# A change to a kernel

A Trainium2 kernel in Tile for eight cores. Each change is traced through the code before it is run; then its result is given, and at the end why.

## The inputs

From the reference program:

~~~python
kernel_name = 'mk_conv_attn_hybrid_d2_conv_nchw128_6d66e5'
~~~

The reference program's inputs, by name, type and shape, before any split over the cores:

~~~text
x: bfloat16 [8, 128, 56, 56]
L0_conv_offset_w: bfloat16 [18, 128, 3, 3]
L0_conv_offset_b: bfloat16 [18]
L0_conv_conv_w: bfloat16 [128, 128, 3, 3]
L1_attn_Wq: bfloat16 [128, 128]
L1_attn_Wk: bfloat16 [128, 128]
L1_attn_Wv: bfloat16 [128, 128]
L1_ffn_gate_w: bfloat16 [64, 128]
L1_ffn_gate_b: bfloat16 [64]
L1_ffn_weight1: bfloat16 [64, 129, 512]
L1_ffn_weight2: bfloat16 [64, 513, 128]
~~~

## The kernel

This version passes the check below. Parts that the changes do not touch are left out, as marked.

~~~python
import contextlib
import ml_dtypes
import numpy as np
import concourse.bass as bass
import concourse.tile as tile
from concourse import mybir
from concourse.libnrt import PhysicalAddress, get_dma_mask_from_physical, logical_to_physical_core_id
from concourse.kernels.custom_comms.mesh import tile_mesh_alltoall_device
F32 = mybir.dt.float32
BF16 = mybir.dt.bfloat16
FP16 = mybir.dt.float16
I32 = mybir.dt.int32
AF = mybir.ActivationFunctionType
ALU = mybir.AluOpType
AX = mybir.AxisListType
GROUPS = [list(range(8))]
H = W = 56
T = H * W
NT = 25
PENALTY = 2.0
MAGIC = 12582912.0
OFF_LIM = 1.999
SCORE_LIM = 60.0
CHUNKS = ((0, 4), (4, 12), (12, 19), (19, 26))
NP = 26 * 128
def input_shard_spec():
    eight = ("core_a", "core_b", "hbm")
    return {
        "x": (eight, None, None, None),
        "L1_ffn_weight1": (eight, None, None),
        "L1_ffn_weight2": (eight, None, None),
    }
def tok(i):
    return min(128, T - 128 * i)
def strip_rows(b):
    if b == 0:
        return 0, 8
    if b == 9:
        return 48, 8
    return 5 * b + 3, 5
# ... lines 41 to 99 left out
    half = np.zeros((128, 3, 128), np.float32)
# ... lines 101 to 107 left out
class Tok:
    def __init__(self, n=1):
        self.n, self.t = n, 0.0
    def hit(self, t):
        self.n -= 1
        self.t = max(self.t, t)
class Bank:
    def __init__(self, pool, n, name):
        self.pool, self.name, self.free = pool, name, [0.0] * n
    def take(self, shape, dt):
        self.free.remove(min(self.free))
        return self.pool.tile(shape, dt, name=self.name)
    def give(self, t):
        self.free.append(t)
class Need:
    def __init__(self, eng, t=0.0, toks=(), bank=None, cols=0, rate=1.05, rank=None):
        self.eng, self.t, self.toks, self.bank, self.cols, self.rate, self.rank = eng, t, toks, bank, cols, rate, rank
class Plan:
    def __init__(self):
        self.now = {"pe": 0.0, "act": 0.0, "dve": 0.0, "pool": 0.0}
        self.tasks = []
        self.at, self.eng = 0.0, None
    def spawn(self, rank, gen):
        self.tasks.append([rank, None, gen])
        self.step(self.tasks[-1])
    def step(self, task):
        try:
            task[1] = next(task[2])
            if task[1].rank is not None:
                task[0] = task[1].rank
        except StopIteration:
            self.tasks.remove(task)
    def use(self, dur):
        self.now[self.eng] = self.at + dur
        return self.at + dur
    def evac(self, cols, rate=1.05):
        return self.use(ACT_FIX + cols * ACT_COL if self.eng == "act" else DVE_FIX + cols * rate / 1000)
# ... lines 145 to 160 left out
    def run(self):
        while self.tasks:
            best = None
            for task in self.tasks:
                c = self.start(task[1])
                if c is not None and (best is None or (c[0], task[0]) < best[0]):
                    best = ((c[0], task[0]), c[1], task)
            assert best is not None, "plan is stuck"
            (self.at, _), self.eng, task = best
            self.step(task)
LAT = 0.2
ACT_FIX, ACT_COL, DVE_FIX = 0.12, 0.00072, 0.07
PE_COL = 0.000515
PT_BUFS = 8
def kernel(tc, ins, outs):
# ... lines 176 to 179 left out
    with contextlib.ExitStack() as st:
# ... lines 181 to 183 left out
        x_sb = keep.tile([128, T], BF16, name="x_sb")
# ... lines 185 to 187 left out
        def load(name, shape, dt, src, pool=const, eng=None):
            t = pool.tile(shape, dt, name=name)
            (eng or nc.sync).dma_start(out=t[:], in_=src)
            return t
        grp = load("grp", [128, 128], F32, tabs["grp"][:, :])
        ident = load("ident", [128, 128], BF16, tabs["eye"][:, :])
        ow = load("ow", [18, 128, 9], BF16, ins["L0_conv_offset_w"].rearrange("o c y x -> o c (y x)"))
        valid = const.tile([128, NP], BF16, name="valid")
# ... lines 196 to 198 left out
        bcs = const.tile([128, 36], BF16, name="bcs")
# ... lines 200 to 212 left out
        gb = const.tile([128, 1], BF16, name="gb")
# ... lines 214 to 216 left out
        b1r = const.tile([32, 128], BF16, name="b1r")
        for e in range(8):
            nc.sync.dma_start(out=b1r[4 * e:4 * e + 4, :], in_=ins["L1_ffn_weight1"][e, 128, :].rearrange("(k p) -> k p", p=128))
        half = load("half", [128, 3, 128], F32, tabs["half"][:, :, :])
        epsc = const.tile([128, 1], F32, name="epsc")
        nc.vector.memset(epsc[:], 1e-5)
        cwT = const.tile([128, 9, 128], BF16, name="cwT")
        amat = const.tile([128, 128], BF16, name="amat")
        wvx = const.tile([128, 129], BF16, name="wvx")
        gwT = const.tile([128, 128], BF16, name="gwT")
        wsp = const.tile([128, 9, 36], BF16, name="wsp")
        gbf = const.tile([128, 1], F32, name="gbf")
        onesf = const.tile([128, 1], F32, name="onesf")
        nc.vector.memset(onesf[:], 1.0)
        gst = keep.tile([128, 6], F32, name="gst")
        flagv = keep.tile([128, 2], F32, name="flagv")
        badm = keep.tile([128, 8], BF16, name="badm")
        nc.gpsimd.memset(badm[:], 0.0)
        bade = keep.tile([128, 8, 8], BF16, name="bade")
        bads = keep.tile([1, 1], F32, name="bads")
        bad = keep.tile([1, 1], I32, name="bad")
        t1 = keep.tile([128, NT, 128], F32, name="t1")
        that = keep.tile([128, NT, 129], BF16, name="that")
        nc.vector.memset(that[:, :, 128:129], 1.0)
        thatT = keep.tile([128, T], BF16, name="thatT")
        qT = keep.tile([128, T], BF16, name="qT")
        t2b = keep.tile([128, NT, 128], BF16, name="t2b")
        h2 = keep.tile([128, NT, 128], BF16, name="h2")
        L = keep.tile([128, 1600], F32, name="L")
        cand = keep.tile([128, 4, 8], F32, name="cand")
        nc.vector.memset(cand[:], -3.0e38)
        plan = Plan()
        def copy_ev(dst, src, relu=False):
            if plan.eng == "act":
                if relu:
                    nc.scalar.activation(dst, src, AF.Relu)
                else:
                    nc.scalar.copy(dst, src)
            elif relu:
                nc.vector.tensor_scalar(dst, src, 0.0, None, ALU.max)
            else:
                nc.vector.tensor_copy(dst, src)
        def layer_norm(srcs, dsts, times, pool):
            k, m = len(srcs), srcs[0].shape[0]
            bst = pool.tile([128, 4, 6], F32, name="bst")
            bmv = pool.tile([128, 4, 2], F32, name="bmv")
            rs = pool.tile([128, 4], F32, name="rs")
# ... lines 264 to 282 left out
            return t
        def project(xo_tile, bank, pool, i0, i1, toks, gate, done):
            n_full = sum(tok(i) for i in range(i0, i1))
            p = None
# ... lines 287 to 319 left out
            t = plan.evac(n_full) + LAT
            bank.give(t)
            done.hit(t)
        def finish(j, po, t_po, po_bank, wk_p, stq, bank, gate, done):
            q0, nq, nk = 512 * j, min(512, T - 512 * j), min(4 * (j + 1), NT)
            yield Need("ev", t_po + LAT, gate, cols=nq)
            osb = wk_p.tile([128, 512], BF16, name="osb")
            copy_ev(osb[:, 0:nq], po[:, 0:nq])
            t_o = plan.evac(nq) + LAT
            po_bank.give(t_o)
            its = list(range(4 * j, nk))
            rd = stq.tile([128, 4], F32, name="rd")
            times = []
            for part in (its[0:2], its[2:4]):
                if not part:
                    continue
                m = tok(part[0])
                yield Need("pe", t_o, (), bank)
                pm = bank.take([128, 512], F32)
                for z, i in enumerate(part):
                    nc.tensor.matmul(pm[0:m, 129 * z:129 * z + 129], osb[:, 128 * (i - 4 * j):128 * (i - 4 * j) + m], wvx[:])
                t = plan.use(0.09 * len(part))
                z0, zn = part[0] - 4 * j, len(part)
                for z, i in enumerate(part):
                    yield Need("dve", t + LAT)
                    if z == 0:
                        nc.vector.reciprocal(rd[0:m, z0:z0 + zn], pm[0:m, 0:129 * zn].rearrange("p (z c) -> p z c", c=129)[:, :, 128])
                        plan.use(0.08)
                        plan.at = plan.now["dve"]
                    nc.vector.scalar_tensor_tensor(t2b[0:m, i, :], pm[0:m, 129 * z:129 * z + 128], rd[0:m, z0 + z:z0 + z + 1], t1[0:m, i, :], ALU.mult, ALU.add)
                    times.append(plan.use(0.26))
                bank.give(times[-1] + LAT)
            t = yield from layer_norm([t2b[0:tok(i), i, :] for i in its], [h2[0:tok(i), i, :] for i in its], times, stq)
            yield Need("pe", t + LAT, (), bank)
            pt = bank.take([128, 1024], BF16)
            for i in its:
                m = tok(i)
                nc.tensor.transpose(pt[:, 128 * (i - 4 * j):128 * (i - 4 * j) + m], h2[0:m, i, :], ident[0:m, 0:m])
            t = plan.use(0.27)
            yield Need("ev", t + LAT, cols=nq, rate=0.56)
            hT = wk_p.tile([128, 512], BF16, name="hT")
            copy_ev(hT[:, 0:nq], pt[:, 0:nq])
            t = plan.evac(nq, 0.56) + LAT
            bank.give(t)
            yield Need("pe", t, (), bank)
            pl = bank.take([128, 512], F32)
            h, g = 64 * (j % 2), j // 2
            nc.tensor.matmul(pl[:, 0:nq], gwT[:], hT[:, 0:nq])
            t = plan.use(0.28)
            yield Need("act", t + LAT)
            lj = L[h:h + 64, 512 * g:512 * g + nq]
            nc.scalar.activation(lj, pl[h:h + 64, 0:nq], AF.Identity, bias=gbf[h:h + 64, :])
            t = plan.evac(nq) + LAT
            bank.give(t)
            yield Need("dve", t)
            nc.vector.max(cand[h:h + 64, g, :], lj)
            done.hit(plan.use(0.6))
        with contextlib.ExitStack() as cs:
# ... lines 378 to 387 left out
            xpad = cp.tile([128, 3472], BF16, name="xpad")
# ... lines 389 to 392 left out
            F = cp.tile([128, 26, 96], FP16, name="F")
            nc.gpsimd.memset(F[:], 0.0)
            xim = x_sb.rearrange("c (h w) -> c h w", h=56)
            stats = cp.tile([128, 7, 6], F32, name="stats")
            for i in range(7):
                nc.vector.bn_stats(stats[:, i, :], x_sb[:, 448 * i:448 * (i + 1)])
            mv = cp.tile([128, 2], F32, name="mv")
            nc.vector.bn_aggr(mv[:], stats[:])
            ex = cp.tile([128, 2], F32, name="ex")
            nc.vector.scalar_tensor_tensor(ex[:, 1:2], mv[:, 0:1], mv[:, 0:1], mv[:, 1:2], ALU.mult, ALU.add)
            nc.vector.tensor_copy(ex[:, 0:1], mv[:, 0:1])
            pg = ps_s.tile([128, 512], F32, name="s")
# ... lines 405 to 412 left out
            po = ps_s.tile([128, 1024], BF16, name="s")
            for n in range(9):
                nc.tensor.transpose(po[:, 18 * n:18 * n + 18], ow[:, :, n], ident[0:18, 0:18])
            wr = cp.tile([128, 9, 18], F32, name="wr")
# ... lines 417 to 421 left out
            mb = cp.tile([128, 9], F32, name="mb")
            nc.vector.tensor_copy(mb[:], gst[:, 0:1].to_broadcast([128, 9]))
            pb = ps_s.tile([128, 512], F32, name="s")
            nc.tensor.matmul(pb[0:9, 0:162], mb[:], wr.rearrange("c n o -> c (n o)"))
            bt = cp.tile([9, 9, 18], F32, name="bt")
            nc.vector.scalar_tensor_tensor(bt.rearrange("a n o -> a (n o)"), pb[0:9, 0:162], -1.0, bmask.rearrange("a n o -> a (n o)"), ALU.mult, ALU.mult)
            bs = cp.tile([9, 18], F32, name="bs")
# ... lines 429 to 431 left out
            S_, O = Bank(ps_s, 7, "s"), Bank(ps_o, 1, "o")
            B = M = S_
            PT = Bank(ap_, PT_BUFS, "pT")
            def evacuate(bank, t, pairs, toks, rate=1.05, relu=False, give=True):
                for dst, src, cols in pairs:
                    yield Need("ev", t + LAT, cols=cols, rate=rate)
                    copy_ev(dst, src, relu)
                    te = plan.evac(cols, rate) + LAT
                if give:
                    bank.give(te)
                for k in toks:
                    k.hit(te)
# ... lines 444 to 452 left out
            pool0 = Tok()
            quad = [Tok() for q in range(7)]
            setup_done = [Tok() for i in range(2)]
            fin_done = [Tok() for j in range(7)]
            conv_read = [Tok(min(7, NT - 7 * k)) for k in range(4)]
            xws, Ss, xgs = {}, {}, {}
            def windows(b):
                dep = [tokXH[b - 2]] if b >= 2 else []
                yield Need("pool", 0.0, dep + ([pool0] if b >= 2 else []), rank=b - 0.6)
                xh = cw2.tile([128, 10, 11, 11], BF16, name="xh")
                src = xim[:, 5 * b:5 * b + 11, 0:11]
                src = bass.AP(tensor=src.tensor, offset=src.offset, ap=[src.ap[0], [5, 10], [56, 11], [1, 11]])
                nc.gpsimd.tensor_scalar(xh[:], src, rstd, gst[:, 5:6], ALU.mult, ALU.add)
                t = plan.use(1.32) + LAT
                for k in (0, 5):
                    yield Need("pe", t, [sampled[b - 3]] if b >= 3 else [], S_, rank=b - 0.6)
                    if k == 0:
                        xws[b] = xw_p.tile([128, 10, 128], BF16, name="xw")
                    pw = S_.take([128, 1024], BF16)
                    for i in range(5):
                        nc.tensor.transpose(pw[0:121, 128 * i:128 * i + 128], xh[:, k + i].rearrange("c h w -> c (h w)"), ident[:])
                    te = plan.use(0.34)
                    if k == 5:
                        tokXH[b].hit(te)
                    plan.spawn(0, evacuate(S_, te, [(xws[b][0:121, k:k + 5, :].rearrange("p k c -> p (k c)"), pw[0:121, 0:640], 640)], [tokW[b]], rate=0.56))
            def f32t(name, k):
                return cp.tile([128, 26, k], F32, name=name)
            def f16t(name, k):
                return cp.tile([128, 26, k], FP16, name=name)
            P, R, D_, FR = f32t("P", 18), f32t("R", 18), f32t("Dd", 18), f32t("FR", 18)
            fe, nw1, nw2, pk = f32t("fe", 9), f32t("nw1", 9), f32t("nw2", 9), f32t("pk", 9)
            NAB = f16t("NAB", 18)
            u, nh, nv, t4, sq1, sq2, nk_, nd = (f16t(nm, 9) for nm in ("u", "nh", "nv", "t4", "sq1", "sq2", "nk", "nd"))
            ft = cp.tile([128, NP], FP16, name="ft")
            OF = R
# ... lines 488 to 511 left out
                def row(k):
                    return Fr[:, s, :, :, k]
                def v4(ap):
                    return ap.rearrange("p t (g j) -> p t g j", g=3)
# ... lines 516 to 520 left out
                def vop(key, dur, f, *after):
                    yield Need("dve", max([tt + LAT] + [done_t[k] for k in after]), rank=R0)
                    f()
                    done_t[key] = plan.use(dur) + 0.1
                def gop(key, f, *after):
                    yield Need("pool", max([tt + LAT] + [done_t[k] + 0.05 for k in after]), rank=R0)
                    f()
                    done_t[key] = plan.use(gt) + 0.1
# ... lines 529 to 531 left out
                yield from vop("D", big, lambda: v.tensor_tensor(D_[:, s], P[:, s], R[:, s], ALU.subtract), "R")
# ... lines 533 to 579 left out
            def xo_parts(r0, rn):
                parts = []
                r = r0
                while r < r0 + rn:
                    k = r // 16
                    e = min(r0 + rn, 16 * (k + 1))
                    if k not in xgs:
                        xgs[k] = xg_p.tile([128, 9, 896], BF16, name="xg")
                    parts.append((xgs[k].rearrange("c n (h w) -> c n h w", w=56), r - 16 * k, r - r0, e - r))
                    r = e
                return parts
            def generate(b):
# ... lines 592 to 597 left out
                S = None
                for n in range(9):
                    yield Need("pe", 0.0, dep, B, rank=b - 0.7 + n / 10)
                    if S is None:
                        S = Ss[b] = cw2.tile([128, 9, 448], BF16, name="S")
# ... lines 603 to 606 left out
            def sample(b):
# ... lines 608 to 614 left out
                Sv = None
                def one(bx, cols, c0, n0, n1, dst):
                    nc.tensor.matmul(dst, xws[b][0:121, bx, :], Sv[:, n0:n1, :, c0:c0 + cols])
                units = []
# ... lines 619 to 637 left out
            def xo_tile(i, n):
                return xgs[i // 7][:, n, 128 * (i % 7):128 * (i % 7) + tok(i)]
            def conv_toks(i):
                row = (128 * i + tok(i) - 1) // 56
                return [tokX[b] for b in nstrip if strip_rows(b)[0] <= row and (b >= 9 or strip_rows(b)[0] + strip_rows(b)[1] > 128 * i // 56 - 1)] + [setup_done[0]]
            def pieces(q):
                gate = [quad[q - 2]] if q >= 2 else []
                i0, i1 = 4 * q, min(4 * q + 4, NT)
                g = project(xo_tile, M, st_p, i0, i1, conv_toks, gate, quad[q])
                k = 0
                for need in g:
                    yield need
                    if k < i1 - i0:
                        conv_read[(i0 + k) // 7].hit(plan.at + 0.68)
                    k += 1
            def attend(j):
                q0, nq = 512 * j, min(512, T - 512 * j)
                units = []
                offd = list(range(4 * j))
                per = 1 if nq == 512 else 8
                for a in range(0, len(offd), per):
                    units.append([(64 * z, i, 0, min(nq, 512), False) for z, i in enumerate(offd[a:a + per])])
                if nq == 512:
                    units.append([(0, 4 * j, 0, 512, True)])
                    units.append([(0, 4 * j + 1, 128, 384, True), (384, 4 * j + 3, 384, 128, True)])
                    units.append([(0, 4 * j + 2, 256, 256, True)])
                else:
                    units.append([(0, 24, 0, 64, True)])
                total = sum(len(g) for g in units)
                box = {"cnt": 0, "po": None, "first": units[0]}
                for k, g in enumerate(units):
                    yield Need("pe", 0.0, [quad[j], quad[j - 1] if j else quad[j]], B)
                    s_ps = B.take([128, 512], F32)
                    for col, i, qo, w, diag in g:
                        m = tok(i)
                        nc.tensor.matmul(s_ps[0:m, col:col + w], thatT[:, 128 * i:128 * i + m], qT[:, q0 + qo:q0 + qo + w])
                    te = plan.use(sum(z[3] * PE_COL for z in g))
                    chain_e.append(Tok())
                    chain_v.append(Tok())
                    plan.spawn(ATT, weigh(j, g, s_ps, te, box, total, len(chain_e) - 1))
            chain_e, chain_v = [Tok(0)], [Tok(0)]
            def weigh(j, g, s_ps, t, box, total, u):
                rows = tok(g[0][1])
                wide = max(z[0] + z[3] for z in g)
                yield Need("act", t + LAT, [chain_e[u - 1]], PT)
                pT = PT.take([128, 512], BF16)
                nc.scalar.activation(pT[0:rows, 0:wide], s_ps[0:rows, 0:wide], AF.Exp)
                t = plan.evac(wide) + LAT
                B.give(t)
                chain_e[u].hit(0.0)
                for col, i, qo, w, diag in g:
                    if diag:
                        yield Need("pool", t)
                        m = tok(i)
                        wd = min(128, w, m)
                        nc.gpsimd.tensor_tensor(pT[0:m, col:col + wd], pT[0:m, col:col + wd], m01[0:m, 0:wd], ALU.mult)
                        t = plan.use(0.3) + LAT
                yield Need("pe", t, [chain_v[u - 1]], O if g is box["first"] else None)
                if box["po"] is None:
                    box["po"] = O.take([128, 512], F32)
                po = box["po"]
                for col, i, qo, w, diag in g:
                    nc.tensor.matmul(po[:, qo:qo + w], that[0:tok(i), i, 1:129], pT[0:tok(i), col:col + w], start=(box["cnt"] == 0), stop=(box["cnt"] == total - 1))
                    box["cnt"] += 1
                t = plan.use(sum(z[3] * PE_COL for z in g))
                PT.give(t + LAT)
                chain_v[u].hit(0.0)
                if box["cnt"] == total:
                    k = ORDER.index(j)
                    plan.spawn(FIN, finish(j, po, t, O, fin, st_f, S_, [fin_done[ORDER[k - 2]]] if k >= 2 else [], fin_done[j]))
            def setup_late():
# ... lines 709 to 728 left out
                wvf = cp.tile([128, 1], F32, name="wvf")
                nc.gpsimd.tensor_copy(wvf[:], wv[:, 0:1])
                wvd = cp.tile([128, 128], BF16, name="wvd")
# ... lines 732 to 747 left out
                a8 = cp.tile([128, 128], F32, name="a8")
# ... lines 749 to 754 left out
                a8b = cp.tile([128, 128], F32, name="a8b")
# ... lines 756 to 768 left out
            def flag():
                fm = cp.tile([128, 1], F32, name="fm")
                yield Need("dve", 0.0, [*tokO, setup_done[1]])
                nc.vector.tensor_reduce(flagv[:, 0:1], OF[:], axis=AX.XY, op=ALU.max, apply_absolute_value=True)
                nc.vector.tensor_scalar(fm[:], flagv[:, 0:1], OFF_LIM, None, ALU.is_lt)
                t = plan.use(0.65)
                yield Need("pe", t + LAT, [], S_)
                pz = S_.take([128, 512], F32)
                nc.tensor.matmul(pz[0:1, 0:1], fm[:], onesf[:], start=True, stop=True)
                nc.tensor.matmul(pz[0:1, 1:2], flagv[:, 1:2], onesf[:], start=True, stop=True)
                t = plan.use(0.1)
                yield Need("dve", t + LAT)
                fl = cp.tile([1, 3], F32, name="fl")
                nc.vector.tensor_scalar(fl[:, 0:1], pz[0:1, 0:1], 127.5, None, ALU.is_gt)
                nc.vector.tensor_scalar(fl[:, 1:2], pz[0:1, 1:2], 1.0, None, ALU.is_lt)
                nc.vector.tensor_tensor(fl[:, 2:3], fl[:, 0:1], fl[:, 1:2], ALU.mult)
                nc.vector.tensor_scalar(badm[0:1, 0:1], fl[:, 2:3], -1.0, 1.0, ALU.mult, ALU.add)
                S_.give(plan.use(0.35) + LAT)
            def chain(*gens):
                for g in gens:
                    yield from g
            FIN, ATT, PROJ = 20, 40, 30
            FEAT = [-9.0] + [min(b for b in nstrip if (sum(strip_rows(b)) * 58 - 1) // 128 >= a) - 2.5 for a, e in CHUNKS[1:]]
            ORDER = (0, 1, 2, 3, 4, 5, 6)
            for c, (a, b) in enumerate(CHUNKS):
                tokF[c].n = len(range(a, b, 8))
            with tc.manual_schedule(engines={mybir.EngineType.PE, mybir.EngineType.Activation, mybir.EngineType.DVE, mybir.EngineType.Pool}):
                plan.spawn(0, chain(*(features(c) for c in range(len(CHUNKS)))))
# ... lines 797 to 801 left out
                for q in range(7):
                    plan.spawn(PROJ + q / 10, pieces(q))
                plan.spawn(ATT + 1, chain(*(attend(j) for j in ORDER)))
                plan.run()
                print("PLAN", plan.now, [(round(x.t,1)) for x in tokX], [round(x.t,1) for x in quad], [round(x.t,1) for x in fin_done])
        def slow_conv():
            with contextlib.ExitStack() as cs:
                sp = cs.enter_context(tc.sbuf_pool(name="sp", bufs=1))
                sp2 = cs.enter_context(tc.sbuf_pool(name="sp2", bufs=2))
                dp = cs.enter_context(tc.tile_pool(name="dp", bufs=1, space=bass.MemoryType.DRAM))
                ps = cs.enter_context(tc.psum_pool(name="ps_slow", bufs=2))
                xo = sp.tile([128, 9, T], BF16, name="xo_s")
                table = dp.tile([3600, 128], BF16, name="table")
                with contextlib.ExitStack() as c2:
                    q1 = c2.enter_context(tc.sbuf_pool(name="q1", bufs=1))
                    zt = q1.tile([120, 3840], BF16, name="zt")
                    nc.vector.memset(zt[:], 0.0)
                    nc.sync.dma_start(out=table[:, :].rearrange("(p a) c -> p (a c)", p=120), in_=zt[:])
                    xn = q1.tile([128, T], BF16, name="xn")
                    nc.vector.tensor_scalar(xn[:], x_sb[:], gst[:, 4:5], gst[:, 5:6], ALU.mult, ALU.add)
                    xr = q1.tile([56, 56, 128], BF16, name="xr")
                    for y in range(56):
                        pt = ps.tile([128, 1024], BF16, name="pt")
# ... lines 825 to 829 left out
                with contextlib.ExitStack() as c2:
                    q1 = c2.enter_context(tc.sbuf_pool(name="q2", bufs=1))
                    ci = q1.tile([128, 26, 9, 3], I32, name="ci")
                    cw_ = q1.tile([128, 26, 9, 3], F32, name="cw_")
                    with contextlib.ExitStack() as c3:
                        q3 = c3.enter_context(tc.sbuf_pool(name="q3", bufs=1))
                        xpad = q3.tile([128, 3472], BF16, name="xpad_s")
                        nc.vector.memset(xpad[:], 0.0)
                        nc.vector.tensor_copy(xpad[:, 0:3364].rearrange("c (h w) -> c h w", h=58)[:, 1:57, 1:57], x_sb.rearrange("c (h w) -> c h w", h=56))
                        orgt = q3.tile([128, 26, 18], BF16, name="orgt")
                        nc.sync.dma_start(out=orgt[:], in_=tabs["org"][:, :, :])
                        P, Q, Gt = (q3.tile([128, 26, 18], F32, name=nm) for nm in ("Ps", "Qs", "Gs"))
                        for t in range(26):
                            po = ps.tile([128, 512], F32, name="pc")
# ... lines 844 to 868 left out
                    for n in range(9):
                        xt = q1.tile([128, 3328], BF16, name="xt")
                        for t in range(26):
                            acc = sp2.tile([128, 128], F32, name="acc")
                            for k in range(3):
                                gk = sp2.tile([128, 128], BF16, name="gk%d" % k)
# ... lines 875 to 879 left out
                            ab = sp2.tile([128, 128], BF16, name="ab")
                            nc.vector.tensor_copy(ab[:], acc[:])
                            pt = ps.tile([128, 1024], BF16, name="pt")
# ... lines 883 to 889 left out
        def slow_attention():
            with contextlib.ExitStack() as cs:
                sp = cs.enter_context(tc.sbuf_pool(name="sa", bufs=2))
                stq = cs.enter_context(tc.sbuf_pool(name="stqs", bufs=2))
                ps = cs.enter_context(tc.psum_pool(name="ps_sa", bufs=2))
                ps_o = cs.enter_context(tc.psum_pool(name="ps_sao", bufs=1))
                ps_m = cs.enter_context(tc.psum_pool(name="ps_sam", bufs=2))
                for j in range(7):
                    po = ps_o.tile([128, 512], F32, name="po")
                    for i in range(4 * j, min(4 * j + 4, NT)):
                        m = tok(i)
                        n = 128 * i + m
                        sc = sp.tile([128, T], F32, name="sc")
                        for a in range(0, n, 512):
                            w = min(512, n - a)
                            pz = ps.tile([128, 512], F32, name="pz")
                            nc.tensor.matmul(pz[0:m, 0:w], qT[:, 128 * i:n], thatT[:, a:a + w])
                            nc.vector.tensor_copy(sc[0:m, a:a + w], pz[0:m, 0:w])
                        pz = ps.tile([128, 1024], BF16, name="pz")
                        nc.tensor.transpose(pz[0:m, 0:m], mneg[0:m, 0:m], ident[0:m, 0:m])
                        nc.vector.tensor_tensor(sc[0:m, 128 * i:n], sc[0:m, 128 * i:n], pz[0:m, 0:m], ALU.add)
                        mx = stq.tile([128, 1], F32, name="mx")
                        nc.vector.tensor_reduce(mx[0:m, :], sc[0:m, 0:n], axis=AX.X, op=ALU.max)
                        nc.vector.tensor_scalar(mx[0:m, :], mx[0:m, :], -1.0, None, ALU.mult)
                        pb = sp.tile([128, T], BF16, name="pb")
                        nc.scalar.activation(pb[0:m, 0:n], sc[0:m, 0:n], AF.Exp, bias=mx[0:m, :])
                        for k in range(i + 1):
                            w = tok(k)
                            pz = ps.tile([128, 1024], BF16, name="pz")
                            nc.tensor.transpose(pz[0:w, 0:m], pb[0:m, 128 * k:128 * k + w], ident[0:m, 0:m])
                            pk = sp.tile([128, 128], BF16, name="pk")
                            nc.vector.tensor_copy(pk[0:w, 0:m], pz[0:w, 0:m])
                            nc.tensor.matmul(po[:, 128 * (i - 4 * j):128 * (i - 4 * j) + m], that[0:w, k, 1:129], pk[0:w, 0:m], start=(k == 0), stop=(k == i))
                    plan.spawn(0, finish(j, po, 0.0, Bank(ps_o, 0, "po"), sp, stq, Bank(ps_m, 2, "m"), [], Tok()))
                    plan.run()
        def experts(stream=None):
            with contextlib.ExitStack() as lt:
                late = lt.enter_context(tc.sbuf_pool(name="late", bufs=1))
                w1 = late.tile([128, 8, 512], BF16, name="w1")
                nc.sync.dma_start(out=w1[:], in_=ins["L1_ffn_weight1"][:, 0:128, :].rearrange("e d h -> d e h"))
                w2 = late.tile([128, 8, 4, 128], BF16, name="w2")
                for e in range(8):
                    nc.sync.dma_start(out=w2[:, e], in_=ins["L1_ffn_weight2"][e, 0:512, :].rearrange("(k p) o -> p k o", p=128))
                D = late.tile([128, 1600], BF16, name="D")
                pooled = late.tile([128, 64], BF16, name="pooled")
                recv1 = late.tile([128, 8, 8], BF16, name="recv1")
                send2 = late.tile([128, 8, 8], BF16, name="send2")
                recv2 = late.tile([128, 8, 8], BF16, name="recv2")
                outT = late.tile([128, T], BF16, name="outT")
                gath = late.tile([128, 8, T], BF16, name="gath")
                with contextlib.ExitStack() as cs:
# ... lines 941 to 946 left out
                    ones64 = fp.tile([64, 128], F32, name="ones64")
                    nc.gpsimd.memset(ones64[:], 1.0)
                    pc = ps_3.tile([128, 512], F32, name="w")
                    for h in range(2):
                        nc.tensor.matmul(pc[:, 32 * h:32 * h + 32], half[:, h, :], cand.rearrange("p g k -> p (g k)"))
                    ca = fp.tile([128, 4, 2, 8], F32, name="ca")
                    nc.vector.tensor_copy(ca.rearrange("p g h k -> p h g k"), pc[:, 0:64].rearrange("p (h g k) -> p h g k", h=2, g=4))
                    caf = ca.rearrange("p g h k -> p (g h k)")
                    top8 = fp.tile([128, 8], F32, name="top8")
                    nc.vector.max(top8[:], caf)
                    nmax = fp.tile([128, 1], F32, name="nmax")
                    nc.vector.tensor_scalar(nmax[:], top8[:, 0:1], -1.0, None, ALU.mult)
                    pr = fp.tile([128, 1600], BF16, name="pr")
                    zs = fp.tile([128, 2], F32, name="zs")
                    nc.gpsimd.memset(zs[:], 0.0)
                    nc.scalar.activation(pr[:, 0:1536], L[:, 0:1536], AF.Exp, bias=nmax[:], accum_out=zs[:, 0:1])
                    nc.scalar.activation(pr[0:64, 1536:1600], L[0:64, 1536:1600], AF.Exp, bias=nmax[0:64, :], accum_out=zs[0:64, 1:2])
                    car = fp.tile([128, 4, 2, 8], F32, name="car")
                    nc.vector.match_replace(car.rearrange("p g h k -> p (g h k)"), top8[:], caf, -3.0e38)
                    nc.vector.tensor_scalar(car[:], car[:], -1.0e38, 3.0e38, ALU.is_gt, ALU.mult)
                    lst = fp.tile([128, 4, 8], F32, name="lst")
                    for h in range(2):
                        hs = slice(64 * h, 64 * h + 64)
                        nc.vector.tensor_tensor(lst[hs], car[hs, :, h, :], ca[hs, :, h, :], ALU.add)
                    pp = ps_1.tile([128, 64], F32, name="pp")
                    first = True
                    for g in range(4):
                        hp, w = (128, 512) if g < 3 else (64, 64)
                        gs = slice(512 * g, 512 * g + w)
                        Lr = fp2.tile([128, 512], F32, name="Lr")
                        nc.vector.match_replace(Lr[0:hp, 0:w], lst[0:hp, g, :], L[0:hp, gs], -3.0e38)
                        nc.vector.scalar_tensor_tensor(D[0:hp, gs], Lr[0:hp, 0:w], -1.0e38, pr[0:hp, gs], ALU.is_lt, ALU.mult)
                        pd = ps_2.tile([128, 512], F32, name="w")
                        m = min(128, w)
                        nt = w // m
                        for t in range(nt):
                            nc.tensor.matmul(pd[0:m, 128 * t:128 * t + hp], D[0:hp, 512 * g + 128 * t:512 * g + 128 * t + m], ident[0:hp, 0:hp])
                        dT = fp2.tile([128, 4, 128], BF16, name="dT")
# ... lines 985 to 990 left out
                    pz = ps_3.tile([128, 512], F32, name="w")
                    nc.tensor.matmul(pz[:, 0:2], half[:, 2, :], zs[:])
                    Zs = fp.tile([128, 1], F32, name="Zs")
                    nc.vector.tensor_reduce(Zs[:], pz[:, 0:2], axis=AX.X, op=ALU.add)
                    rz = fp.tile([128, 1], F32, name="rz")
                    nc.vector.reciprocal(rz[:], Zs[:])
                    dg = fp.tile([128, 64], F32, name="dg")
                    nc.vector.tensor_scalar(dg[0:64, :], half[0:64, 0, 0:64], rz[0:64, :], None, ALU.mult)
                    pzb = ps_3.tile([128, 512], F32, name="w")
                    nc.tensor.matmul(pzb[:, 0:64], ones64[0:64, :], dg[0:64, :])
                    rzb = fp.tile([128, 64], F32, name="rzb")
# ... lines 1002 to 1004 left out
                    ph = ps_2.tile([128, 32, 8], F32, name="w")
# ... lines 1006 to 1009 left out
                    hg = fp.tile([128, 32, 8], BF16, name="hg")
                    nc.scalar.activation(hg[:], ph[:], AF.Gelu)
                    py = ps_2.tile([128, 8, 8], F32, name="w")
# ... lines 1013 to 1018 left out
                    pz = ps_2.tile([128, 512], F32, name="w")
                    for h in range(2):
                        nc.tensor.matmul(pz[64 * h:64 * h + 64, 0:128], recv2.rearrange("p r e -> p (r e)"), ident[:])
                    oe = fp.tile([128, 128], BF16, name="oe")
                    nc.vector.tensor_scalar(oe[:], pz[:, 0:128], rz[:], None, ALU.mult)
                    for j in range(7):
                        a, b = 4 * j, min(4 * j + 4, NT)
                        w = min(512, T - 512 * j)
                        pf = ps_f.tile([128, 512], F32, name="pf")
# ... lines 1028 to 1032 left out
                        if j % 2:
                            nc.scalar.copy(outT[:, 512 * j:512 * j + w], pf[:, 0:w])
                        else:
                            nc.vector.tensor_copy(outT[:, 512 * j:512 * j + w], pf[:, 0:w])
                    gather_out(tc, nc, out, outT, gath, pid, stream)
        with tc.collective(replica_groups=GROUPS, shared_outs=[bade[:]], sems=1) as cc:
            (recv,) = cc.sems
            cc.remote_dma_broadcast_einops(bade[:], badm[:], remote_sem=recv, repeat="R p f -> S p R f")
            cc.wait_inc(recv, 16, acquire=[bade[:]])
        nc.gpsimd.tensor_tensor(bade[0:1, 0:4, 0], bade[0:1, 0:4, 0], bade[0:1, 4:8, 0], ALU.add)
        nc.gpsimd.tensor_tensor(bade[0:1, 0:2, 0], bade[0:1, 0:2, 0], bade[0:1, 2:4, 0], ALU.add)
        nc.gpsimd.tensor_tensor(bads[:], bade[0:1, 0:1, 0], bade[0:1, 1:2, 0], ALU.add)
        nc.gpsimd.tensor_scalar(bad[:], bads[:], 1.0, None, ALU.min)
        experts()
        badv = nc.values_load(bad[0:1, 0:1], min_val=0, max_val=1)
        with tc.If(badv != 0, preferred_fallthrough_block=False):
            slow_conv()
            slow_attention()
            experts("again")
CUTS = (0, 512, 1024, 1536, 2048, 2560, T)
def gather_out(tc, nc, out, outT, gath, pid, stream):
    outv = out.rearrange("b c h w -> c b (h w)")
    cuts = list(zip(CUTS[:-1], CUTS[1:]))
    with tc.collective(replica_groups=GROUPS, shared_outs=[gath[:]], sems=len(cuts), stream=stream) as cc:
        for arm in tc.SwitchCoreId([mybir.EngineType.Pool], n=512):
            rank = arm.logical % 8
            root = logical_to_physical_core_id(arm.logical - rank, arm.node_id_4 & 1, trn_type="TRN2")
            if rank == 0:
                cc.wait_entry_barrier(synchronizes=[gath[:]])
                inc = 0
                for r in range(1, 8):
                    ph = logical_to_physical_core_id(arm.logical + r, arm.node_id_4 & 1, trn_type="TRN2")
                    inc += bin(get_dma_mask_from_physical(ph, root)).count("1")
                for sem, (a, b) in zip(cc.sems, cuts):
                    cc.wait_inc(sem, inc, acquire=[gath[:, :, a:b]])
            else:
                mask = get_dma_mask_from_physical(arm.pa.phys, root)
                for sem, (a, b) in zip(cc.sems, cuts):
                    cc.remote_dma(gath[:, rank, a:b], outT[:, a:b], remote_sem=sem, pid=PhysicalAddress.from_phys(root).pnc, routing_id=arm.pa.rid, dma_engine_mask=mask)
    with tc.If(pid == 0):
        for a, b in cuts:
            nc.sync.dma_start(out=outv[:, 0, a:b], in_=outT[:, a:b])
        for a, b in cuts:
            nc.sync.dma_start(out=outv[:, 1:8, a:b], in_=gath[:, 1:8, a:b])
~~~

## The check

Each version is built for the chip and then run in the instruction-level simulator with its race detector on. The run must end, and the outputs must be finite and agree with the reference within bounds. A version can fail by a data race, a semaphore race, a deadlock, NaN or inf, wrong values, a read of memory that it has not written, or a refusal by the build. The simulator fills memory that was never written with NaN and refuses most reads of bytes that still belong to an earlier tile. Tile gives a tile its slot at its first write; tiles of one tag take their slots in the order in which the code first writes them, while other ready work may be reordered; a deadlock over slots is found when the kernel is built.

## Change 1, to the kernel above

~~~diff
--- before.py
+++ after.py
@@ -320,14 +320,14 @@
             t = plan.evac(n_full) + LAT
             bank.give(t)
             done.hit(t)
-        def finish(j, po, t_po, po_bank, wk_p, stq, bank, gate, done):
-            q0, nq, nk = 512 * j, min(512, T - 512 * j), min(4 * (j + 1), NT)
+        def finish(i0, i1, po, t_po, po_bank, wk_p, stq, bank, gate, done):
+            nq = sum(tok(i) for i in range(i0, i1))
             yield Need("ev", t_po + LAT, gate, cols=nq)
             osb = wk_p.tile([128, 512], BF16, name="osb")
             copy_ev(osb[:, 0:nq], po[:, 0:nq])
             t_o = plan.evac(nq) + LAT
             po_bank.give(t_o)
-            its = list(range(4 * j, nk))
+            its = list(range(i0, i1))
             rd = stq.tile([128, 4], F32, name="rd")
             times = []
             for part in (its[0:2], its[2:4]):
@@ -337,9 +337,9 @@
                 yield Need("pe", t_o, (), bank)
                 pm = bank.take([128, 512], F32)
                 for z, i in enumerate(part):
-                    nc.tensor.matmul(pm[0:m, 129 * z:129 * z + 129], osb[:, 128 * (i - 4 * j):128 * (i - 4 * j) + m], wvx[:])
+                    nc.tensor.matmul(pm[0:m, 129 * z:129 * z + 129], osb[:, 128 * (i - i0):128 * (i - i0) + m], wvx[:])
                 t = plan.use(0.09 * len(part))
-                z0, zn = part[0] - 4 * j, len(part)
+                z0, zn = part[0] - i0, len(part)
                 for z, i in enumerate(part):
                     yield Need("dve", t + LAT)
                     if z == 0:
@@ -354,7 +354,7 @@
             pt = bank.take([128, 1024], BF16)
             for i in its:
                 m = tok(i)
-                nc.tensor.transpose(pt[:, 128 * (i - 4 * j):128 * (i - 4 * j) + m], h2[0:m, i, :], ident[0:m, 0:m])
+                nc.tensor.transpose(pt[:, 128 * (i - i0):128 * (i - i0) + m], h2[0:m, i, :], ident[0:m, 0:m])
             t = plan.use(0.27)
             yield Need("ev", t + LAT, cols=nq, rate=0.56)
             hT = wk_p.tile([128, 512], BF16, name="hT")
@@ -363,17 +363,19 @@
             bank.give(t)
             yield Need("pe", t, (), bank)
             pl = bank.take([128, 512], F32)
+            j, c0 = i0 // 4, 128 * (i0 % 4)
             h, g = 64 * (j % 2), j // 2
             nc.tensor.matmul(pl[:, 0:nq], gwT[:], hT[:, 0:nq])
-            t = plan.use(0.28)
+            t = plan.use(nq * PE_COL + 0.02)
             yield Need("act", t + LAT)
-            lj = L[h:h + 64, 512 * g:512 * g + nq]
-            nc.scalar.activation(lj, pl[h:h + 64, 0:nq], AF.Identity, bias=gbf[h:h + 64, :])
+            nc.scalar.activation(L[h:h + 64, 512 * g + c0:512 * g + c0 + nq], pl[h:h + 64, 0:nq], AF.Identity, bias=gbf[h:h + 64, :])
             t = plan.evac(nq) + LAT
             bank.give(t)
-            yield Need("dve", t)
-            nc.vector.max(cand[h:h + 64, g, :], lj)
-            done.hit(plan.use(0.6))
+            if i1 % 4 == 0 or i1 == NT:
+                yield Need("dve", t)
+                nc.vector.max(cand[h:h + 64, g, :], L[h:h + 64, 512 * g:512 * g + c0 + nq])
+                t = plan.use(0.6)
+            done.hit(t)
         with contextlib.ExitStack() as cs:
             cp = cs.enter_context(tc.sbuf_pool(name="cp", bufs=1))
             cw2 = cs.enter_context(tc.sbuf_pool(name="cw2", bufs=2))
@@ -453,7 +455,8 @@
             pool0 = Tok()
             quad = [Tok() for q in range(7)]
             setup_done = [Tok() for i in range(2)]
-            fin_done = [Tok() for j in range(7)]
+            BLOCKS = [(0, 4), (4, 8), (8, 12), (12, 16), (16, 20), (20, 22), (24, 25), (22, 24)]
+            fin_done = [Tok() for x in BLOCKS]
             conv_read = [Tok(min(7, NT - 7 * k)) for k in range(4)]
             xws, Ss, xgs = {}, {}, {}
             def windows(b):
@@ -650,23 +653,25 @@
                     if k < i1 - i0:
                         conv_read[(i0 + k) // 7].hit(plan.at + 0.68)
                     k += 1
-            def attend(j):
-                q0, nq = 512 * j, min(512, T - 512 * j)
+            def attend(x):
+                i0, i1 = BLOCKS[x]
+                q0, nq = 128 * i0, sum(tok(i) for i in range(i0, i1))
                 units = []
-                offd = list(range(4 * j))
-                per = 1 if nq == 512 else 8
-                for a in range(0, len(offd), per):
-                    units.append([(64 * z, i, 0, min(nq, 512), False) for z, i in enumerate(offd[a:a + per])])
-                if nq == 512:
-                    units.append([(0, 4 * j, 0, 512, True)])
-                    units.append([(0, 4 * j + 1, 128, 384, True), (384, 4 * j + 3, 384, 128, True)])
-                    units.append([(0, 4 * j + 2, 256, 256, True)])
+                if i1 - i0 == 4:
+                    units.append([(0, i0, 0, 512, True)])
+                    units.append([(0, i0 + 1, 128, 384, True), (384, i0 + 3, 384, 128, True)])
+                    units.append([(0, i0 + 2, 256, 256, True)])
+                elif i1 - i0 == 2:
+                    units.append([(0, i0, 0, 256, True), (256, i0 + 1, 128, 128, True)])
                 else:
-                    units.append([(0, 24, 0, 64, True)])
+                    units.append([(0, i0, 0, nq, True)])
+                per = 512 // nq
+                for a in range(0, i0, per):
+                    units.append([(nq * z, i, 0, nq, False) for z, i in enumerate(range(a, min(a + per, i0)))])
                 total = sum(len(g) for g in units)
                 box = {"cnt": 0, "po": None, "first": units[0]}
                 for k, g in enumerate(units):
-                    yield Need("pe", 0.0, [quad[j], quad[j - 1] if j else quad[j]], B)
+                    yield Need("pe", 0.0, [quad[q] for q in range((i1 - 1) // 4 + 1)], B)
                     s_ps = B.take([128, 512], F32)
                     for col, i, qo, w, diag in g:
                         m = tok(i)
@@ -674,9 +679,9 @@
                     te = plan.use(sum(z[3] * PE_COL for z in g))
                     chain_e.append(Tok())
                     chain_v.append(Tok())
-                    plan.spawn(ATT, weigh(j, g, s_ps, te, box, total, len(chain_e) - 1))
+                    plan.spawn(ATT, weigh(x, g, s_ps, te, box, total, len(chain_e) - 1))
             chain_e, chain_v = [Tok(0)], [Tok(0)]
-            def weigh(j, g, s_ps, t, box, total, u):
+            def weigh(x, g, s_ps, t, box, total, u):
                 rows = tok(g[0][1])
                 wide = max(z[0] + z[3] for z in g)
                 yield Need("act", t + LAT, [chain_e[u - 1]], PT)
@@ -703,8 +708,7 @@
                 PT.give(t + LAT)
                 chain_v[u].hit(0.0)
                 if box["cnt"] == total:
-                    k = ORDER.index(j)
-                    plan.spawn(FIN, finish(j, po, t, O, fin, st_f, S_, [fin_done[ORDER[k - 2]]] if k >= 2 else [], fin_done[j]))
+                    plan.spawn(FIN, finish(*BLOCKS[x], po, t, O, fin, st_f, S_, [fin_done[x - 2]] if x >= 2 else [], fin_done[x]))
             def setup_late():
                 for k in (0, 5):
                     nn = range(k, min(k + 5, 9))
@@ -789,7 +793,6 @@
                     yield from g
             FIN, ATT, PROJ = 20, 40, 30
             FEAT = [-9.0] + [min(b for b in nstrip if (sum(strip_rows(b)) * 58 - 1) // 128 >= a) - 2.5 for a, e in CHUNKS[1:]]
-            ORDER = (0, 1, 2, 3, 4, 5, 6)
             for c, (a, b) in enumerate(CHUNKS):
                 tokF[c].n = len(range(a, b, 8))
             with tc.manual_schedule(engines={mybir.EngineType.PE, mybir.EngineType.Activation, mybir.EngineType.DVE, mybir.EngineType.Pool}):
@@ -801,7 +804,7 @@
                 plan.spawn(7.2, flag())
                 for q in range(7):
                     plan.spawn(PROJ + q / 10, pieces(q))
-                plan.spawn(ATT + 1, chain(*(attend(j) for j in ORDER)))
+                plan.spawn(ATT + 1, chain(*(attend(x) for x in range(len(BLOCKS)))))
                 plan.run()
                 print("PLAN", plan.now, [(round(x.t,1)) for x in tokX], [round(x.t,1) for x in quad], [round(x.t,1) for x in fin_done])
         def slow_conv():
@@ -920,9 +923,9 @@
                             pk = sp.tile([128, 128], BF16, name="pk")
                             nc.vector.tensor_copy(pk[0:w, 0:m], pz[0:w, 0:m])
                             nc.tensor.matmul(po[:, 128 * (i - 4 * j):128 * (i - 4 * j) + m], that[0:w, k, 1:129], pk[0:w, 0:m], start=(k == 0), stop=(k == i))
-                    plan.spawn(0, finish(j, po, 0.0, Bank(ps_o, 0, "po"), sp, stq, Bank(ps_m, 2, "m"), [], Tok()))
+                    plan.spawn(0, finish(4 * j, min(4 * j + 4, NT), po, 0.0, Bank(ps_o, 0, "po"), sp, stq, Bank(ps_m, 2, "m"), [], Tok()))
                     plan.run()
-        def experts(stream=None):
+        def experts(exact, stream=None):
             with contextlib.ExitStack() as lt:
                 late = lt.enter_context(tc.sbuf_pool(name="late", bufs=1))
                 w1 = late.tile([128, 8, 512], BF16, name="w1")
@@ -961,21 +964,25 @@
                     nc.gpsimd.memset(zs[:], 0.0)
                     nc.scalar.activation(pr[:, 0:1536], L[:, 0:1536], AF.Exp, bias=nmax[:], accum_out=zs[:, 0:1])
                     nc.scalar.activation(pr[0:64, 1536:1600], L[0:64, 1536:1600], AF.Exp, bias=nmax[0:64, :], accum_out=zs[0:64, 1:2])
-                    car = fp.tile([128, 4, 2, 8], F32, name="car")
-                    nc.vector.match_replace(car.rearrange("p g h k -> p (g h k)"), top8[:], caf, -3.0e38)
-                    nc.vector.tensor_scalar(car[:], car[:], -1.0e38, 3.0e38, ALU.is_gt, ALU.mult)
-                    lst = fp.tile([128, 4, 8], F32, name="lst")
-                    for h in range(2):
-                        hs = slice(64 * h, 64 * h + 64)
-                        nc.vector.tensor_tensor(lst[hs], car[hs, :, h, :], ca[hs, :, h, :], ALU.add)
+                    if exact:
+                        car = fp.tile([128, 4, 2, 8], F32, name="car")
+                        nc.vector.match_replace(car.rearrange("p g h k -> p (g h k)"), top8[:], caf, -3.0e38)
+                        nc.vector.tensor_scalar(car[:], car[:], -1.0e38, 3.0e38, ALU.is_gt, ALU.mult)
+                        lst = fp.tile([128, 4, 8], F32, name="lst")
+                        for h in range(2):
+                            hs = slice(64 * h, 64 * h + 64)
+                            nc.vector.tensor_tensor(lst[hs], car[hs, :, h, :], ca[hs, :, h, :], ALU.add)
                     pp = ps_1.tile([128, 64], F32, name="pp")
                     first = True
                     for g in range(4):
                         hp, w = (128, 512) if g < 3 else (64, 64)
                         gs = slice(512 * g, 512 * g + w)
-                        Lr = fp2.tile([128, 512], F32, name="Lr")
-                        nc.vector.match_replace(Lr[0:hp, 0:w], lst[0:hp, g, :], L[0:hp, gs], -3.0e38)
-                        nc.vector.scalar_tensor_tensor(D[0:hp, gs], Lr[0:hp, 0:w], -1.0e38, pr[0:hp, gs], ALU.is_lt, ALU.mult)
+                        if exact:
+                            Lr = fp2.tile([128, 512], F32, name="Lr")
+                            nc.vector.match_replace(Lr[0:hp, 0:w], lst[0:hp, g, :], L[0:hp, gs], -3.0e38)
+                            nc.vector.scalar_tensor_tensor(D[0:hp, gs], Lr[0:hp, 0:w], -1.0e38, pr[0:hp, gs], ALU.is_lt, ALU.mult)
+                        else:
+                            nc.vector.scalar_tensor_tensor(D[0:hp, gs], L[0:hp, gs], top8[0:hp, 7:8], pr[0:hp, gs], ALU.is_ge, ALU.mult)
                         pd = ps_2.tile([128, 512], F32, name="w")
                         m = min(128, w)
                         nt = w // m
@@ -1034,21 +1041,37 @@
                             nc.scalar.copy(outT[:, 512 * j:512 * j + w], pf[:, 0:w])
                         else:
                             nc.vector.tensor_copy(outT[:, 512 * j:512 * j + w], pf[:, 0:w])
+                    if not exact:
+                        cnt = fp.tile([128, 4], F32, name="cnt")
+                        nc.gpsimd.memset(cnt[:], 0.0)
+                        junk = fp.tile([128, 512], BF16, name="junk")
+                        for g in range(4):
+                            hp, w = (128, 512) if g < 3 else (64, 64)
+                            nc.vector.tensor_scalar(junk[0:hp, 0:w], L[0:hp, 512 * g:512 * g + w], top8[0:hp, 7:8], None, ALU.is_ge, ALU.add, accum_out=cnt[0:hp, g:g + 1])
+                        pk = ps_3.tile([128, 512], F32, name="w")
+                        nc.tensor.matmul(pk[:, 0:4], half[:, 2, :], cnt[:])
+                        cs1 = fp.tile([128, 2], F32, name="cs1")
+                        nc.vector.tensor_reduce(cs1[:, 0:1], pk[:, 0:4], axis=AX.X, op=ALU.add)
+                        nc.vector.tensor_scalar(cs1[:, 1:2], cs1[:, 0:1], 8.0, None, ALU.is_equal)
+                        pk = ps_3.tile([128, 512], F32, name="w")
+                        nc.tensor.matmul(pk[0:1, 0:1], cs1[:, 1:2], onesf[:])
+                        nc.vector.tensor_scalar(badm[0:1, 1:2], pk[0:1, 0:1], 127.5, None, ALU.is_lt)
                     gather_out(tc, nc, out, outT, gath, pid, stream)
+        experts(False)
         with tc.collective(replica_groups=GROUPS, shared_outs=[bade[:]], sems=1) as cc:
             (recv,) = cc.sems
             cc.remote_dma_broadcast_einops(bade[:], badm[:], remote_sem=recv, repeat="R p f -> S p R f")
             cc.wait_inc(recv, 16, acquire=[bade[:]])
-        nc.gpsimd.tensor_tensor(bade[0:1, 0:4, 0], bade[0:1, 0:4, 0], bade[0:1, 4:8, 0], ALU.add)
-        nc.gpsimd.tensor_tensor(bade[0:1, 0:2, 0], bade[0:1, 0:2, 0], bade[0:1, 2:4, 0], ALU.add)
-        nc.gpsimd.tensor_tensor(bads[:], bade[0:1, 0:1, 0], bade[0:1, 1:2, 0], ALU.add)
+        nc.gpsimd.tensor_tensor(bade[0:1, 0:4, 0:2], bade[0:1, 0:4, 0:2], bade[0:1, 4:8, 0:2], ALU.add)
+        nc.gpsimd.tensor_tensor(bade[0:1, 0:2, 0:2], bade[0:1, 0:2, 0:2], bade[0:1, 2:4, 0:2], ALU.add)
+        nc.gpsimd.tensor_tensor(bade[0:1, 0:1, 0:2], bade[0:1, 0:1, 0:2], bade[0:1, 1:2, 0:2], ALU.add)
+        nc.gpsimd.tensor_tensor(bads[:], bade[0:1, 0, 0:1], bade[0:1, 0, 1:2], ALU.add)
         nc.gpsimd.tensor_scalar(bad[:], bads[:], 1.0, None, ALU.min)
-        experts()
         badv = nc.values_load(bad[0:1, 0:1], min_val=0, max_val=1)
         with tc.If(badv != 0, preferred_fallthrough_block=False):
             slow_conv()
             slow_attention()
-            experts("again")
+            experts(True, "again")
 CUTS = (0, 512, 1024, 1536, 2048, 2560, T)
 def gather_out(tc, nc, out, outT, gath, pid, stream):
     outv = out.rearrange("b c h w -> c b (h w)")
~~~

### Trace

1. The hunks in order.
   - `finish`: takes `i0, i1` instead of `j`. Touches `osb`, `rd`, `pt`, `pl`, `L` (row half `h`, columns `512*g+c0`) and `cand`; the `max` runs only when `i1 % 4 == 0 or i1 == NT`.
   - `BLOCKS`: eight attention blocks, with quad 5 split and tile 24 placed between its halves. `fin_done` has eight tokens.
   - `attend` / `weigh`: units are built per block, diagonal first. Touches score banks `S_`, the single bank `O` and `PT`.
   - `ORDER` is removed; the chain and `slow_attention` calls are rewritten.
   - `experts(exact, ...)`: the selection is either the old `match_replace` form or a threshold `L >= top8[7]`.
   - Count block: new tiles `cnt`, `junk`, `cs1`, two `pk` in `ps_3` tag `w`; writes `badm[0:1, 1:2]`.
   - `experts(False)` moves above the `bade` collective; the sums are over two columns.

2. Coverage of `BLOCKS`: 0-4, 4-8, 8-12, 12-16, 16-20, 20-22, 24-25, 22-24 name each of the 25 tiles once.
   - x=0: `nq`=512, `j`=0, `c0`=0.
   - x=5: `nq`=256, `j`=5, `h`=64, `g`=2, `c0`=0, so `L[64:128, 1024:1280]`; 22 % 4 = 2, so no `max`.
   - x=6: `nq`=64, `j`=6, `h`=0, `g`=3, so `L[0:64, 1536:1600]`; `max` over 64 values.
   - x=7: `c0`=256, so `L[64:128, 1280:1536]`; `max` reads 1024:1536.

   Can x=7's `max` be issued before x=5 has written its half? The gate `[fin_done[x - 2]]` makes x=7's first step need `fin_done[5]`, hit only after x=5's activation has been issued. Tile then sees the RAW in program order and adds the wait. `cand` gets seven (h, g) slots as before; the eighth keeps -3.0e38.

3. Units of `attend`. For x=1: `(0,4,0,512)`, then `(0,5,128,384),(384,7,384,128)`, then `(0,6,256,256)`, then four full off-diagonal units; `total`=8. For x=5: `(0,20,0,256),(256,21,128,128)`, then `per`=2 and ten units; `total`=22. For x=7: eleven off-diagonal units. For x=6: `(0,24,0,64)`, then `per`=8 and three units, columns to 512; its diagonal unit has 64 rows and 64 columns. No unit passes 512 fp32, one bank.

   Is every pT column read by a matmul written? `wide` for x=5's first unit is 384, and scores fill 0:256 and 256:384. Yes. Off-diagonal units have 128 rows, as i < 24 there.

4. Accumulation into `po`. Diagonal units now come first, some narrower than `po`. Could `start` cover only part of the columns, leaving stale has_written bits or stale data? The Trainium skill's PSUM page says a first matmul clears the bits of its bank and quadrants, and later ones add where set and overwrite where clear. Count 0 writes `qo`=0 with width 512, 256 or 64, which is all of `nq`. Later narrower writes add onto set bits. `chain_v[u - 1]` keeps issue order, and `stop` falls at `total - 1`. No column is lost.

   The mask: `wd = min(128, w, m)` multiplies the first `wd` columns of each diagonal part. For `(256, 21, 128, 128)` those are queries of tile 21 against keys of tile 21. Correct. Tile 20's keys against tile 21's queries remain unmasked, as causal order requires.

5. Operands of scores: the gate now lists `quad[0..(i1-1)//4]`; x=6 needs all seven, x=7 six. `thatT` and `qT` for these tiles are therefore issued earlier. `t1` and `that` follow from the same `project`; its inside is partly left out.

6. Can the plan get stuck? `O` has one bank; x's first AV waits for `po_bank.give` in finish(x-1), which is gated on `fin_done[x-3]`. Finish needs an `S_` bank. A stall needs eight pT and seven score banks held, 15 units, while finish(x-3) is unfinished. Between lie the blocks x-2 and x-1: for x=7 those are x=5 (11 units) and x=6 (4 units). Finish(4) needs few banks and has rank 20 against 40; a bank returns after every exp until pT is exhausted. The fewest units lie between at x=7. Finish(4) can run during x=5's eleven units, and finish(6) needs only finish(4). The printed lines show no cycle, though the exact plan times are not printable by hand.

   Slots in `fin` and `st_f`: the gate x-2 leaves at most two finishes open, as before.

7. `finish` inside: for x=5 the parts are `[20,21]` and `[]`, and `continue` handles the second. For x=6 the part is `[24]`, m=64. `layer_norm` gets k=2 or 1; it reads `k, m = len(srcs), srcs[0].shape[0]`, its remaining lines are left out. In `slow_attention` the arguments `4 * j, min(4 * j + 4, NT)` give the old indices. No printed line still uses `ORDER`.

8. Threshold selection. `half[:, h, :]` brings both halves' candidates to each expert's partition, so `top8` is per expert on both 64-row halves. The old `match_replace` already depended on these fp32 values surviving the PE bit for bit. `L >= top8[7]` then picks eight unless the eighth ties. For g=3, `hp`=64 keeps unwritten `L[64:128, 1536:]` unread. `top8[0:hp, 7:8]` is an fp32 [P,1] operand on VectorE in SBUF, all starts at partition 0: legal.
   - When `exact` is False, `car`, `lst`, `Lr` are not read elsewhere in printed lines.

9. The count. `tensor_scalar(junk, ..., ALU.is_ge, ALU.add, accum_out=cnt[...])` has no second scalar, and the second op is the reduction; the sum lands in fp32, only 0/1 go to BF16 `junk`. `cnt[64:128, 3]` is zero from the memset, so the matmul reads no NaN. `half[:, 2, :]` sums both halves, the reduce gives 8, `is_equal` gives 1, the second matmul gives 128, and 128 < 127.5 gives 0 in `badm`. A tie gives 1 and the exact path.
   - The two `pk` share tag `w`: the first is released after the reduce, which precedes the second's first write in dependency order. No cycle, even with one slot.
   - Could the low-precision check object? The accumulator is fp32; that leaves a small doubt only.

10. Space: the fast call loses `Lr` (2048 B a slot), `car` 256, `lst` 128; it gains `junk` 1024, `cnt` 16, `cs1` 8. It shrinks; the exact call is unchanged.

11. Moved collective. `badm` is zeroed at the start, `[0,0]` is written by `flag`, `[0,1]` in `experts(False)`, and all precede the broadcast. Could a fast core's broadcast meet core 0 still in the gather? It writes `bade`, in `keep`, which nothing else uses, with its own `recv` from `sems=1` and `shared_outs=[bade[:]]` declared. Each core enters the collectives in one order: the all-to-alls (left out), gather, bade. Core 0's gather wait needs only sends that precede the peers' bade step, so no circular wait. The pid-dependent `If` holds no collective.
    - `bade[0:1, 0:4, 0:2]` sums 8 to 4 to 2 to 1 ranks; `bads` adds both columns, each [1,1]. The counts 0 to 16 are exact. Pool instructions act on partition 0 and Tile orders them. All cores take the same branch.

12. Weighing. No certain fault was found. The riskiest new access is x=7's `max` over `L[64:128, 1024:1536]`, closed by `[fin_done[x - 2]]`. Lesser doubts are the plan's stall margin, the accumulating `tensor_scalar`, and the collective placed after a core-dependent branch. The forecast is a pass.

Verdict before the run: it passes the check (chance of passing: 75 in 100).

### Result

The version failed with a semaphore race.

~~~text
concourse.bass_interp.WorkerRaceCondition: Worker process crashed during simulation: 1 (exit code 1), 2 (exit code 1), 3 (exit code 1), 4 (exit code 1), 5 (exit code 1), 6 (exit code 1), 7 (exit code 1), 8 (exit code 1)
Worker 1 raised bass_rust.SemaphoreRace: Pool (I-3052) waits for semaphore $255 monotonic_255 >= 48, which can be met by core 0 (I-3025) (incremented it to 34), core 7 (I-3025) (incremented it to 36), core 5 (I-3025) (incremented it to 38), core 6 (I-3025) (incremented it to 40), core 2 (I-3025) (incremented it to 42), core 4 (I-3025) (incremented it to 44), core 1 (I-3025) (incremented it to 46), core 3 (I-3025) (incremented it to 48) and also by core 1 (I-3025) (incremented it to 46), core 3 (I-3025) (incremented it to 48), core 1 (I-6184) (incremented it to 50), core 7 (I-6184) (incremented [cut]
(The other workers' errors are in this exception's `raised`, and on stderr.)
~~~

## Trying a fix

The message, cut at its end, has Pool's I-3052 wait for $255 >= 48, meant for eight increments of 2 by I-3025 (34 to 48). I-6184 on cores 1 and 7 can stand in for some. Each collective likely opens with such a round: two all-to-alls reach 32, the gather 48, and `bade`, now placed after `experts(False)`, 64. The 512 arms of `tc.SwitchCoreId` likely fill the numbers between. Ranks 1 to 7 only send in the gather, so a peer's next signal follows neither this core's wait nor all counted increments. Moving the collective set this off. A repair must keep its round off the gather's semaphore. `stream=`, already used for `"again"`, likely does so and keeps the late count; `"again"` already separates the other collective after a gather.

~~~diff
--- before.py
+++ after.py
@@ -1059,5 +1059,5 @@
                     gather_out(tc, nc, out, outT, gath, pid, stream)
         experts(False)
-        with tc.collective(replica_groups=GROUPS, shared_outs=[bade[:]], sems=1) as cc:
+        with tc.collective(replica_groups=GROUPS, shared_outs=[bade[:]], sems=1, stream="flags") as cc:
             (recv,) = cc.sems
             cc.remote_dma_broadcast_einops(bade[:], badm[:], remote_sem=recv, repeat="R p f -> S p R f")
~~~

With its own stream the `bade` collective should count its entry signals on another semaphore, so nothing follows the gather's round on $255 outside the `If`. The new semaphore would see one round only. The risk is that a stream does not separate the entry semaphore, or that a third stream needs an order or a semaphore that the build refuses. The count code and the fast selection have not yet been judged by values either. A pass is somewhat more likely than not. Chance of passing: 62 in 100.

The patched version passed the check.

The run confirms that `stream="flags"` removes the reported race. Which collective owns the earlier round, that it is an entry round and that the 512 arms fill the numbers stay guesses at left-out lines; the patched version was not run on a chip. The patch cures the sharing and keeps the change, at the cost of a stream. "must keep its round off the gather's semaphore" is too strong: ordering peers' increments, perhaps by placing `bade` before `gather_out`, could also serve, untested.

## Why change 1 failed

The detector decides the case. For a wait for at least a count, an increment that it did not count is safe when ordered after the wait, or after the increments that it did count. A peer's increment for the flags collective was ordered after neither. In the gather `cc.wait_inc` adds no such order for ranks 1 to 7, since only rank 0's arm calls it.

Before the change the flags collective came ahead of `experts()`, and no printed collective of the default stream followed the gather; the repeat used `"again"`.

On a chip no harm is shown by the message or printed code; only the checker objects.

The trace in hindsight. Step 11 stopped short at "with its own `recv` from `sems=1`". It did not ask which stream stands behind the collective, or which semaphore that stream shares with the collectives before it. It then checked memory (`bade`) and circular waiting, but never whether a peer's increment could meet an older wait.

The printed code offered the clue. `gather_out` passes `stream=stream`, the second run is `experts(True, "again")`, while the first run and the flags collective both use the default. The patched version differs in that one argument and passes. It helps to write the sequence as exchanges, gather, flags, and to ask what the gather's data tells each non-root core about its peers: it tells them nothing, because the data goes to the root alone.

Its remark "Each core enters the collectives in one order" is no answer, since equal program order on each core does not order a peer's increment against this core's wait.

Step 12 repeated the omission: its one doubt about the collective was that it is "placed after a core-dependent branch". Steps 2, 3 and 10 hold.

To carry over. When a collective is moved behind others on the same stream, check for each receiver whether something orders its last wait, or the increments which that wait counts, before the peers' next increments; a gather to one root does not do that.
